# A change to a kernel

A Trainium2 kernel in Tile for eight cores. Each change is traced through the code before it is run; then its result is given, and at the end why.

## The inputs

From the reference program:

~~~python
kernel_name = 'mk_adaln_d1_jaxref_r4_cf851a'
_drawn_inputs = setup_float32
def setup_float32(seed: int=0):
    np.random.seed(seed)
    _w = jnp.asarray
    def _L0_attn_setup():
        import jax, jax.numpy as jnp
        import numpy as np
        B, SQ, H = (2, 512, 512)
        NH = 16
        HN = H // NH
        key = jax.random.key(0)
        ks = jax.random.split(key, 6)
        query = jax.random.normal(ks[0], (B, SQ, H), dtype=jnp.float32)
        k_in = jax.random.normal(ks[1], (B, SQ, H), dtype=jnp.float32)
        v_in = jax.random.normal(ks[2], (B, SQ, H), dtype=jnp.float32)
        Wqkv = jax.random.normal(ks[3], (3 * H, H), dtype=jnp.float32) * (1.0 / np.sqrt(H))
        Wproj = jax.random.normal(ks[4], (H, H), dtype=jnp.float32) * (1.0 / np.sqrt(H))
        bproj = jnp.zeros((H,), dtype=jnp.float32)
        return {'query': query, 'key': k_in, 'value': v_in, 'Wqkv': Wqkv, 'Wproj': Wproj, 'bproj': bproj}
    _L0_attn_in = _L0_attn_setup()
    def _L0_ffn_setup():
        import jax, jax.numpy as jnp
        import numpy as np
        B, S, D, H = (4, 512, 512, 2048)
        def fwht(x):
            orig_shape = x.shape
            n = orig_shape[-1]
            x = x.reshape(-1, n)
            h = 1
            while h < n:
                xb = x.reshape(-1, n // (2 * h), 2, h)
                a = xb[:, :, 0, :]
                b = xb[:, :, 1, :]
                x = jnp.stack([a + b, a - b], axis=2).reshape(-1, n)
                h *= 2
            scale = jnp.asarray(1.0 / np.sqrt(n), dtype=x.dtype)
            return (x * scale).reshape(orig_shape)
        key = jax.random.key(0)
        kx, k1, k2, k3 = jax.random.split(key, 4)
        x = jax.random.normal(kx, (B, S, D), dtype=jnp.float32)
        W1 = jax.random.normal(k1, (H, D), dtype=jnp.float32) * (1.0 / np.sqrt(D))
        W2 = jax.random.normal(k2, (D, H), dtype=jnp.float32) * (1.0 / np.sqrt(H))
        W3 = jax.random.normal(k3, (H, D), dtype=jnp.float32) * (1.0 / np.sqrt(D))
        return {'x': x, 'W1': W1, 'W2': W2, 'W3': W3}
    _L0_ffn_in = _L0_ffn_setup()
    _L0_c = _w((lambda *s: np.random.randn(*s).astype(np.float32) * 0.05)(2, 512))
    _L0_wmod = _w((lambda *s: np.random.randn(*s).astype(np.float32) * 0.05)(512, 6 * 512) * 512 ** (-0.5))
    _d = {'L0_attn_query': _L0_attn_in['query'], 'L0_attn_key': _L0_attn_in['key'], 'L0_attn_value': _L0_attn_in['value'], 'L0_attn_Wqkv': _L0_attn_in['Wqkv'], 'L0_attn_Wproj': _L0_attn_in['Wproj'], 'L0_attn_bproj': _L0_attn_in['bproj'], 'L0_ffn_W1': _L0_ffn_in['W1'], 'L0_ffn_W2': _L0_ffn_in['W2'], 'L0_ffn_W3': _L0_ffn_in['W3'], 'L0_c': _L0_c, 'L0_wmod': _L0_wmod}
    _x0 = _d['L0_attn_query']
    _d['L0_attn_query'] = jax.random.normal(jax.random.fold_in(jax.random.key(0), 1), (2, 2048, 512), dtype=_x0.dtype)
    del _x0
    return _d
def setup_float32(seed=0):
    import zlib
    import numpy as np
    out = dict(_drawn_inputs(seed))
    spreads = {'L0_attn_bproj': (0.0, 1.191)}
    factors = {'L0_attn_Wqkv': 3.951, 'L0_attn_Wproj': 3.93}
    for name, (base, spread) in spreads.items():
        noise = np.random.default_rng([zlib.crc32(name.encode()), seed]).standard_normal(out[name].shape)
        drawn = base * np.exp(spread * noise) if base else spread * noise
        out[name] = jnp.asarray(drawn.astype(out[name].dtype))
    for name, factor in factors.items():
        out[name] = (out[name] * factor).astype(out[name].dtype)
    return out
def setup_inputs():
    return {k: jnp.asarray(v).astype(jnp.bfloat16) for k, v in setup_float32(0).items()}
~~~

## The kernel

This version passes the check below.

~~~python
import contextlib
import numpy as np
import ml_dtypes
import concourse.bass as bass
import concourse.tile as tile
from concourse import mybir
BF = mybir.dt.bfloat16
F32 = mybir.dt.float32
AF = mybir.ActivationFunctionType
ALU = mybir.AluOpType
ET = mybir.EngineType
GROUPS = [list(range(8))]
NORM = 1.0 / float(np.sqrt(32.0))
SHIFT = 62.0
EPS = 1e-5
PIECES = [(0, 64), (512, 64), (1024, 64), (1536, 32), (1792, 32)]
PIECE_OF = [0, 0, 1, 1, 2, 2, 3, 4]
LAST_QC = (1, 3, 5, 6, 7)
def input_shard_spec():
    eight = ("core_a", "core_b", "hbm")
    return {
        "L0_ffn_W1": (eight, None),
        "L0_ffn_W3": (eight, None),
        "L0_ffn_W2": (eight, None),
        "L0_attn_Wproj": (eight, None),
    }
def _hadamard(n):
    h = np.ones((1, 1), np.float32)
    while h.shape[0] < n:
        h = np.block([[h, h], [h, -h]])
    return h
def kernel(tc, ins, outs):
    nc = tc.nc
    out = outs[0]
    x = ins["L0_attn_query"]
    xf = x[:, :, :].rearrange("b t d -> (b t) d")
    wqkv = ins["L0_attn_Wqkv"]
    wmod = ins["L0_wmod"]
    cin = ins["L0_c"]
    ident_d = nc.inline_tensor(np.eye(128, dtype=np.float32).astype(ml_dtypes.bfloat16), "ident_const")
    had_d = nc.inline_tensor(_hadamard(128).astype(ml_dtypes.bfloat16), "had_const")
    pid = nc.partition_id()
    b_own = pid // 4
    half = (pid // 2) % 2
    par = pid % 2
    with contextlib.ExitStack() as st:
        const = st.enter_context(tc.sbuf_pool(name="const", bufs=1))
        work = st.enter_context(tc.sbuf_pool(name="work", bufs=2))
        ppool = st.enter_context(tc.sbuf_pool(name="ppool", bufs=2))
        psum = st.enter_context(tc.psum_pool(name="psum", bufs=1))
        pv = {}
        spool = [None, None]
        rot = [["MA", "MB"], 0]
        held = [None]
        def open_phase(name, banks):
            if spool[0] is not None:
                spool[1].close()
            spool[1] = contextlib.ExitStack()
            spool[0] = spool[1].enter_context(tc.psum_pool(name=name, bufs=1))
            rot[0] = banks
            rot[1] = 0
        slow = {}
        last = [None]
        now = [0]
        def mtile(shape, dtype, name):
            banks = rot[0]
            order = [banks[(rot[1] + i) % len(banks)] for i in range(len(banks))]
            order = [t for t in order if t != held[0]]
            tag = next((t for t in order if slow.get(t, 0) <= now[0]), order[0])
            rot[1] = banks.index(tag) + 1
            last[0] = tag
            slow.pop(tag, None)
            return (psum if tag in ("MA", "MB") else spool[0]).tile(shape, dtype, name=name, tag=tag)
        def hold():
            held[0] = last[0]
        def release():
            held[0] = None
        st.callback(lambda: spool[1].close())
        open_phase("psA", ["MA", "MC"])
        xb = [const.tile([128, 8, 512], BF, name=f"xb{i}", tag="og", bufs=2) for i in range(2)]
        wm = [const.tile([128, 4, 512], BF, name=f"wm{i}", tag="fw", bufs=2) for i in range(2)]
        wmr = const.tile([128, 4, 256], BF, name="wmr")
        call = const.tile([12, 128], BF, name="call")
        ident = const.tile([128, 128], BF, name="ident")
        had = const.tile([128, 128], BF, name="had")
        bp = const.tile([1, 512], BF, name="bp")
        xr = const.tile([128, 5, 512], BF, name="xr")
        def load_x(eng, n0, n):
            eng.dma_start(
                out=xb[n0 // 8][:, n0 % 8 : n0 % 8 + n, :],
                in_=xf[bass.ds(b_own * 2048 + 128 * n0, 128 * n), :].rearrange("(n p) d -> p n d", p=128),
            )
        load_x(nc.sync, 0, 2)
        load_x(nc.scalar, 2, 2)
        nc.gpsimd.dma_start(out=call[0:4, :], in_=cin[bass.ds(b_own, 1), :].rearrange("b (k p) -> (b k) p", p=128))
        nc.gpsimd.dma_start(out=call[4:12, :], in_=cin[:, :].rearrange("b (k p) -> (b k) p", p=128))
        nc.gpsimd.dma_start(out=ident[:], in_=ident_d[:, :])
        for i in range(2):
            nc.scalar.dma_start(
                out=wm[i][:], in_=wmod[:, 512 * i : 512 * i + 512].rearrange("(k p) n -> p k n", p=128)
            )
        WT = const.tile([128, 4, 4, 96], BF, name="WT")
        base = (half * 8 + par) * 96
        for i in range(4):
            nc.sync.dma_start_transpose(out=WT[:, :, i, :], in_=wqkv[bass.ds(base + 192 * i, 96), :])
        load_x(nc.sync, 4, 4)
        load_x(nc.sync, 8, 4)
        load_x(nc.sync, 12, 4)
        mhalf = const.tile([128, 4], F32, name="mhalf")
        nc.vector.memset(mhalf[:], -0.5)
        Vaug = const.tile([128, 16, 4, 33], BF, name="Vaug")
        nc.vector.memset(Vaug[:, :, :, 32:33], 1.0)
        ones = const.tile([1, 128], BF, name="ones")
        nc.vector.memset(ones[:], 1.0)
        warm = const.tile([128, 512], BF, name="warm")
        nc.vector.memset(warm[:], 0.0)
        hT = const.tile([128, 4, 2048], BF, name="hT")
        mv = const.tile([128, 16, 2], F32, name="mv")
        KT = const.tile([128, 2048], BF, name="KT")
        QT = const.tile([128, 2048], BF, name="QT")
        WR = const.tile([128, 4, 3, 128], BF, name="WR")
        sT = const.tile([128, 12], BF, name="sT")
        msc = const.tile([128, 8], F32, name="msc")
        def pe_warm(n):
            wt = psum.tile([128, 512], F32, name="wt", tag="PV")
            for _ in range(n):
                nc.tensor.matmul(wt[:], warm[:, 0:128], warm[:], start=True, stop=True)
        xns = {}
        def ln_chunk(j):
            xc = xb[j // 2][:, 4 * (j % 2) : 4 * (j % 2) + 4, :]
            xn = work.tile([128, 4, 512], BF, name="xn")
            stt = work.tile([128, 4, 6], F32, name="stt")
            ve = work.tile([128, 4], F32, name="ve")
            rs = work.tile([128, 4], F32, name="rs")
            for t in range(4):
                nc.vector.bn_stats(stt[:, t, :], xc[:, t, :])
                nc.vector.bn_aggr(mv[:, 4 * j + t, :], stt[:, t, :])
                yield
            nc.vector.tensor_scalar(ve[:], mv[:, 4 * j : 4 * j + 4, 1], EPS, None, op0=ALU.add)
            nc.gpsimd.tensor_tensor(rs[:], ve[:], mhalf[:], ALU.pow)
            yield
            for t in range(4):
                n = 4 * j + t
                nc.vector.tensor_scalar(
                    xn[:, t, :], xc[:, t, :], mv[:, n, 0:1], rs[:, t : t + 1], op0=ALU.subtract, op1=ALU.mult
                )
                if t % 2:
                    yield
            xns[j] = xn
        def h_chunk(j, engs):
            xn = xns.pop(j)
            for c2 in range(2):
                T = mtile([128, 2, 512], BF, "T")
                for c in range(2):
                    ch = 2 * c2 + c
                    for t in range(4):
                        nc.tensor.transpose(
                            T[:, c, 128 * t : 128 * t + 128], xn[:, t, 128 * ch : 128 * ch + 128], ident[:]
                        )
                    if c == 0:
                        hold()
                        yield ("c", 512)
                release()
                for c in range(2):
                    ch = 2 * c2 + c
                    o = hT[:, ch, 512 * j : 512 * j + 512]
                    if engs[ch] == "a":
                        nc.scalar.activation(
                            out=o, in_=T[:, c, :], func=AF.Identity, scale=msc[:, 4 + ch : 5 + ch], bias=msc[:, ch : ch + 1]
                        )
                    else:
                        nc.vector.tensor_scalar(
                            o, T[:, c, :], msc[:, 4 + ch : 5 + ch], msc[:, ch : ch + 1], op0=ALU.mult, op1=ALU.add
                        )
                yield ("c", 512)
        def mod_own():
            th = const.tile([12, 128], F32, name="th")
            nc.scalar.activation(out=th[:], in_=call[:], func=AF.Tanh, scale=0.5)
            sl = const.tile([12, 128], F32, name="sl")
            slb = const.tile([12, 128], BF, name="slb")
            nc.vector.scalar_tensor_tensor(sl[:], th[:], 1.0, call[:], op0=ALU.add, op1=ALU.mult)
            nc.vector.tensor_scalar(slb[:], sl[:], 0.5, None, op0=ALU.mult)
            yield
            ps_c = mtile([128, 12], BF, "ps_c")
            nc.tensor.transpose(ps_c[:], slb[:], ident[0:12, 0:12])
            nc.vector.tensor_copy(sT[:], ps_c[:])
            yield
            ps_m = mtile([128, 8], F32, "ps_m")
            for m in range(8):
                for k in range(4):
                    nc.tensor.matmul(
                        ps_m[:, m : m + 1],
                        wm[m // 4][:, k, 128 * (m % 4) : 128 * (m % 4) + 128],
                        sT[:, k : k + 1],
                        start=(k == 0),
                        stop=(k == 3),
                    )
            nc.vector.tensor_copy(msc[:, 0:4], ps_m[:, 0:4])
            nc.vector.tensor_scalar(msc[:, 4:8], ps_m[:, 4:8], 1.0, None, op0=ALU.add)
        def reorder_w():
            for t, eng in ((1, nc.scalar), (0, nc.gpsimd), (2, nc.scalar)):
                o = WR[:, :, t, :].rearrange("p c (i d) -> p c i d", i=4)
                i = WT[:, :, :, 32 * t : 32 * t + 32]
                if eng is nc.scalar:
                    eng.copy(o, i)
                else:
                    eng.tensor_copy(o, i)
        W13s = const.tile([128, 2, 4, 256], BF, name="W13s")
        W2s = const.tile([128, 16, 64], BF, name="W2s")
        Wps = const.tile([128, 4, 64], BF, name="Wps")
        W13 = const.tile([128, 8, 2, 4, 256], BF, name="W13")
        W2g = const.tile([128, 8, 16, 64], BF, name="W2g")
        PM = const.tile([128, 8, 512], BF, name="PM")
        pms = const.tile([128, 512], BF, name="pms")
        ga = const.tile([128, 512], F32, name="ga")
        gb = const.tile([128, 512], F32, name="gb")
        cb1 = const.tile([128, 512], F32, name="cb1")
        sb = const.tile([128, 512], F32, name="sb")
        def broadcast(dst, src, pattern="R p f -> S p R f", stream=None):
            with tc.collective(replica_groups=GROUPS, shared_outs=[dst], sems=1, stream=stream) as cc:
                inc = cc.remote_dma_broadcast_einops(dst, src, remote_sem=cc.sems[0], repeat=pattern)
                cc.wait_inc(cc.sems[0], inc, acquire=[dst])
        def weights_load():
            nc.sync.dma_start_transpose(out=W2s[:], in_=ins["L0_ffn_W2"][:, :])
            nc.sync.dma_start_transpose(out=Wps[:], in_=ins["L0_attn_Wproj"][:, :])
            nc.sync.dma_start_transpose(out=W13s[:, 0], in_=ins["L0_ffn_W1"][:, :])
            nc.sync.dma_start_transpose(out=W13s[:, 1], in_=ins["L0_ffn_W3"][:, :])
            nc.sync.dma_start(out=had[:], in_=had_d[:, :])
            nc.sync.dma_start(
                out=wmr[:], in_=wmod[:, bass.ds(pid * 256 + 1024, 256)].rearrange("(k p) n -> p k n", p=128)
            )
            nc.sync.dma_start(out=bp[:], in_=ins["L0_attn_bproj"][:].unsqueeze(0))
            for p, (q0, T) in enumerate(PIECES):
                for b in range(2):
                    nc.sync.dma_start(out=xr[64 * b : 64 * b + T, p, :], in_=x[b, bass.ds(pid * T + q0, T), :])
        W2h = const.tile([128, 16, 64], BF, name="W2h")
        had16 = [None]
        def weights_gp():
            srep = const.tile([128, 4, 2, 64], BF, name="srep")
            cur = W2s
            for s in range(4):
                h = 1 << s
                nxt = const.tile([128, 16, 64], BF if s == 3 else F32, name=f"fw{s}", tag="fw", bufs=2)
                cv = cur[:].rearrange("p (a two h) d -> p a two h d", two=2, h=h)
                nv = nxt[:].rearrange("p (a two h) d -> p a two h d", two=2, h=h)
                nc.gpsimd.tensor_tensor(nv[:, :, 0], cv[:, :, 0], cv[:, :, 1], ALU.add)
                yield
                nc.gpsimd.tensor_tensor(nv[:, :, 1], cv[:, :, 0], cv[:, :, 1], ALU.subtract)
                yield
                cur = nxt
            had16[0] = (srep, cur)
            for k in range(4):
                nc.gpsimd.tensor_copy(srep[:, k, 0, :], sT[:, 4 + k : 5 + k].to_broadcast([128, 64]))
                nc.gpsimd.tensor_copy(srep[:, k, 1, :], sT[:, 8 + k : 9 + k].to_broadcast([128, 64]))
            nc.gpsimd.tensor_copy(pms[:, 0:256], Wps[:].rearrange("p a b -> p (a b)"))
            yield
        def weights_pe():
            srep, cur = had16[0]
            ps_r = mtile([128, 256], F32, "ps_r")
            for k in range(4):
                nc.tensor.matmul(ps_r[:], srep[:, k, :, :], wmr[:, k, :], start=(k == 0), stop=(k == 3))
            nc.vector.tensor_copy(pms[:, 256:512], ps_r[:])
            yield ("c", 1024)
            for hh in range(2):
                ps_h = mtile([128, 8, 64], F32, "ps_h")
                nc.tensor.matmul(ps_h[:], had[:], cur[:, 8 * hh : 8 * hh + 8, :], start=True, stop=True)
                nc.vector.tensor_copy(W2h[:, 8 * hh : 8 * hh + 8, :], ps_h[:])
                yield ("c", 512)
            broadcast(PM[:], pms[:])
            broadcast(
                W13[:].rearrange("p r a b c -> p r (a b c)"), W13s[:].rearrange("p a b c -> p (a b c)")
            )
            broadcast(W2g[:].rearrange("p r a b -> p r (a b)"), W2h[:].rearrange("p a b -> p (a b)"))
        def weights_post():
            mods = PM[:, :, 256:512].rearrange("p (m h) f -> p m h f", h=2)
            def guard(dst, m):
                sg = work.tile([128, 512], F32, name="sg", tag="tA")
                d = dst[:].rearrange("p (h f) -> p h f", h=2)
                s_ = sg[:].rearrange("p (h f) -> p h f", h=2)
                nc.vector.tensor_scalar(s_, mods[:, m], 0.0, 0.5, op0=ALU.is_ge, op1=ALU.subtract)
                nc.vector.scalar_tensor_tensor(d, mods[:, m], -1.0, mods[:, m], op0=ALU.mult, op1=ALU.max)
                nc.vector.scalar_tensor_tensor(d, d, 0.25, s_, op0=ALU.max, op1=ALU.mult)
            guard(ga, 0)
            guard(gb, 3)
            nc.gpsimd.tensor_copy(sb[:].rearrange("p (h f) -> p h f", h=2), mods[:, 1])
            nc.gpsimd.tensor_scalar(
                cb1[:].rearrange("p (h f) -> p h f", h=2), mods[:, 2], 1.0, None, op0=ALU.add
            )
        def proj_t(t, j, dst):
            for ch in range(4):
                nc.tensor.matmul(
                    dst, WR[:, ch, t, :], hT[:, ch, 512 * j : 512 * j + 512], start=(ch == 0), stop=(ch == 3)
                )
        def k_chunk(j, dst, eng=None):
            proj_t(1, j, dst)
            if eng == "a":
                nc.scalar.copy(KT[:, 512 * j : 512 * j + 512], dst)
            else:
                nc.vector.tensor_copy(KT[:, 512 * j : 512 * j + 512], dst)
        def q_chunk(j, dst, eng=None):
            proj_t(0, j, dst)
            nc.vector.tensor_copy(QT[:, 512 * j : 512 * j + 512], dst)
        def v_chunk(j, dst, eng=None):
            for t in range(4):
                n = 4 * j + t
                for ch in range(4):
                    nc.tensor.matmul(
                        dst[:, 128 * t : 128 * t + 128],
                        hT[:, ch, 128 * n : 128 * n + 128],
                        WR[:, ch, 2, :],
                        start=(ch == 0),
                        stop=(ch == 3),
                    )
            o = Vaug[:, 4 * j : 4 * j + 4, :, 0:32]
            i = dst.rearrange("p (t h d) -> p t h d", t=4, h=4)
            if eng == "a":
                nc.scalar.copy(o, i)
            else:
                nc.vector.tensor_copy(o, i)
        hids = {T: const.tile([128, 16, 2, 64], BF, name=f"hid{T}") for T in (64, 32)}
        units = [
            (qc, ktp, h) for j in range(4) for qc in range(2) for ktp in (2 * j, 2 * j + 1) for h in range(4)
        ]
        units += [(qc, ktp, h) for qc in range(2, 8) for ktp in range(8) for h in range(4)]
        NA = 32
        groups = [units[2 * i : 2 * i + 2] for i in range(NA)]
        i = 2 * NA
        while i < len(units):
            n = 3 if len(groups) % 2 == 0 else 2
            groups.append(units[i : i + n])
            i += n
        rstat = const.tile([128, 2, 8], F32, name="rstat")
        nc.vector.memset(rstat[:], 1.0)
        send = [const.tile([128, 8, 64], BF, name=f"send{J}") for J in range(5)]
        recv = [const.tile([128, 8, 64], BF, name=f"recv{J}") for J in range(5)]
        P_tiles = {}
        def emit_qk(g):
            us = groups[g]
            tag = f"S{g % 2}"
            S = spool[0].tile([128, len(us), 512], F32, name=tag, tag=tag)
            for kk in range(2):
                for u, (qc, ktp, h) in enumerate(us):
                    kt = 2 * ktp + kk
                    nc.tensor.matmul(
                        S[:, u, 256 * kk : 256 * kk + 256],
                        KT[32 * h : 32 * h + 32, 128 * kt : 128 * kt + 128],
                        QT[32 * h : 32 * h + 32, 256 * qc : 256 * qc + 256],
                        start=True,
                        stop=True,
                    )
            P = ppool.tile([128, len(us), 512], BF, name=f"P{g % 2}")
            nc.scalar.activation(out=P[:], in_=S[:], func=AF.Exp, scale=NORM, bias=-SHIFT)
            P_tiles[g] = P
        def emit_pv(g):
            P = P_tiles.pop(g)
            done = []
            for u, (qc, ktp, h) in enumerate(groups[g]):
                if ktp == 0 and h == 0:
                    pv[qc] = psum.tile([128, 2, 4, 33], F32, name="PV", tag="MB" if qc == 1 else "PV")
                for kk in range(2):
                    for qb in range(2):
                        kt = 2 * ktp + kk
                        nc.tensor.matmul(
                            pv[qc][:, qb, h, :],
                            P[:, u, 256 * kk + 128 * qb : 256 * kk + 128 * qb + 128],
                            Vaug[:, kt, h, :],
                            start=(kt == 0 and h == 0 and qb == 0),
                            stop=(kt == 15 and h == 3 and qb == 1),
                            skip_group_check=True,
                        )
                if ktp == 7 and h == 3:
                    finish_pv(qc)
                    done.append(qc)
            return done
        norm_ctx = {}
        def finish_pv(qc):
            p = pv.pop(qc)
            rl = work.tile([128, 8], F32, name="rl")
            nc.vector.reciprocal(rl[:], p[:, :, :, 32].rearrange("p a b -> p (a b)"))
            ctx = work.tile([128, 2, 4, 32], BF, name="ctx")
            nc.vector.tensor_tensor(
                ctx[:].rearrange("p a b d -> p (a b) d"),
                p[:, :, :, 0:32].rearrange("p a b d -> p (a b) d"),
                rl[:].unsqueeze(2).to_broadcast([128, 8, 32]),
                ALU.mult,
            )
            nc.vector.tensor_tensor(rstat[:, 0, :], rstat[:, 0, :], rl[:], ALU.max)
            nc.vector.tensor_tensor(rstat[:, 1, :], rstat[:, 1, :], rl[:], ALU.min)
            norm_ctx[qc] = ctx
        def finish_qc(qc):
            ctx = norm_ctx.pop(qc)
            pt = mtile([128, 256], BF, "pt")
            for qb in range(2):
                nc.tensor.transpose(
                    pt[:, 128 * qb : 128 * qb + 128], ctx[:, qb].rearrange("p h d -> p (h d)"), ident[:]
                )
            p = PIECE_OF[qc]
            if PIECES[p][1] == 64:
                o, i = send[p][:, 4 * (qc % 2) : 4 * (qc % 2) + 4, :], pt[:].rearrange("p (s t) -> p s t", s=4)
            else:
                o, i = send[p][:, :, 0:32], pt[:].rearrange("p (s t) -> p s t", s=8)
            nc.vector.tensor_copy(o, i)
            if qc in LAST_QC:
                with tc.collective(replica_groups=GROUPS, shared_outs=[recv[p][:]], sems=1) as cc:
                    inc = cc.remote_dma_broadcast_einops(
                        recv[p][:], send[p][:], remote_sem=cc.sems[0], rearrange="R p S f -> S p R f"
                    )
                    cc.wait_inc(cc.sems[0], inc, acquire=[recv[p][:]])
        x2s, h2s = {}, {}
        def ffn_a(J):
            m0 = mtile([128, 512], F32, "m0")
            for ch in range(4):
                nc.tensor.matmul(
                    m0[:],
                    recv[J][:, 2 * ch : 2 * ch + 2, :],
                    PM[:, :, 64 * ch : 64 * ch + 64],
                    start=(ch == 0),
                    stop=False,
                )
                hold()
                yield ("c", 512)
            release()
            nc.tensor.matmul(m0[:], ones[:], bp[:], start=False, stop=True)
            t0 = work.tile([128, 512], F32, name="t0", tag="tA")
            x2 = work.tile([128, 512], F32, name="x2", bufs=3)
            nc.vector.tensor_tensor(t0[:], m0[:], ga[:], ALU.mult)
            nc.vector.scalar_tensor_tensor(x2[:], t0[:], 2.0, xr[:, J, :], op0=ALU.mult, op1=ALU.add)
            s6 = work.tile([128, 6], F32, name="s6")
            m2 = work.tile([128, 2], F32, name="m2")
            nc.vector.bn_stats(s6[:], x2[:])
            nc.vector.bn_aggr(m2[:], s6[:])
            v2 = work.tile([128, 1], F32, name="v2")
            r2 = work.tile([128, 1], F32, name="r2")
            nc.vector.tensor_scalar(v2[:], m2[:, 1:2], EPS, None, op0=ALU.add)
            nc.gpsimd.tensor_tensor(r2[:], v2[:], mhalf[:, 0:1], ALU.pow)
            t1 = work.tile([128, 512], F32, name="t1", tag="tA")
            h2 = work.tile([128, 512], BF, name="h2", bufs=3)
            nc.vector.scalar_tensor_tensor(t1[:], x2[:], m2[:, 0:1], cb1[:], op0=ALU.subtract, op1=ALU.mult)
            nc.vector.scalar_tensor_tensor(h2[:], t1[:], r2[:], sb[:], op0=ALU.mult, op1=ALU.add)
            x2s[J], h2s[J] = x2, h2
            yield ("c", 512)
        def ffn_b(J, slot):
            yield ("until", slot)
            x2, h2 = x2s.pop(J), h2s.pop(J)
            T = PIECES[J][1]
            mt = mtile([128, 4, 2, 64], BF, "mt")
            for ch in range(4):
                nc.tensor.transpose(
                    mt[:, ch].rearrange("p b t -> p (b t)"), h2[:, 128 * ch : 128 * ch + 128], ident[:]
                )
            h2T = work.tile([128, 4, 2 * T], BF, name="h2T", tag=f"h2T{T}", bufs=1)
            nc.vector.tensor_copy(h2T[:].rearrange("p c (b t) -> p c b t", b=2), mt[:, :, :, 0:T])
            yield ("wait", 1)
            hid = hids[T]
            for i in range(4):
                for w in range(2):
                    dst = mtile([128, 4, 2 * T], F32, ("mg", "mu")[w])
                    hold()
                    for q in range(4):
                        for ch in range(4):
                            nc.tensor.matmul(
                                dst[:, q, :],
                                W13[:, 2 * i + q // 2, w, ch, 128 * (q % 2) : 128 * (q % 2) + 128],
                                h2T[:, ch, :],
                                start=(ch == 0),
                                stop=(ch == 3),
                            )
                        if q < 3:
                            yield ("c", 8 * T)
                    if w == 0:
                        slow[held[0]] = now[0] + 2
                    release()
                    if w == 0:
                        tt = work.tile([128, 4, 2 * T], F32, name="tt", tag="tt", bufs=2)
                        uu = work.tile([128, 4, 2 * T], F32, name="uu", tag="uu", bufs=2)
                        nc.scalar.activation(out=tt[:], in_=dst[:], func=AF.Tanh, scale=0.5)
                        nc.vector.scalar_tensor_tensor(uu[:], tt[:], 1.0, dst[:], op0=ALU.add, op1=ALU.mult)
                    else:
                        nc.vector.tensor_tensor(
                            hid[:, 4 * i : 4 * i + 4, :, 0:T],
                            uu[:].rearrange("p q (b t) -> p q b t", b=2),
                            dst[:].rearrange("p q (b t) -> p q b t", b=2),
                            ALU.mult,
                        )
                    yield ("c", 8 * T)
            yield ("wait", 1)
            mo = mtile([128, 512], F32, "mo")
            hold()
            for o in range(16):
                nc.tensor.matmul(
                    mo[:],
                    hid[:, o].rearrange("p b t -> p (b t)"),
                    W2g[:, :, o, :],
                    start=(o == 0),
                    stop=(o == 15),
                )
                if o < 15:
                    yield ("c", 512)
            release()
            t2 = work.tile([128, 512], F32, name="t2", tag="tA")
            ob = work.tile([128, 512], BF, name="ob")
            nc.vector.tensor_tensor(t2[:], mo[:], gb[:], ALU.mult)
            nc.vector.scalar_tensor_tensor(
                ob[:], t2[:], 1.0 / float(np.sqrt(2048.0)), x2[:], op0=ALU.mult, op1=ALU.add
            )
            g_ = const.tile([128, 8, 512], BF, name="og", tag="og", bufs=2)
            q0 = PIECES[J][0]
            if T == 64:
                broadcast(g_[:], ob[:], stream="out")
            else:
                for b in range(2):
                    broadcast(g_[64 * b : 64 * b + T], ob[64 * b : 64 * b + T], stream="out")
            for b in range(2):
                nc.sync.dma_start(
                    out=out[b, q0 : q0 + 8 * T, :].rearrange("(R t) d -> t R d", R=8),
                    in_=g_[64 * b : 64 * b + T, :, :],
                )
            yield ("c", 512)
        def chunk(j):
            yield from h_chunk(j, "vvvv")
            yield ("wait", 1)
            dst = mtile([128, 512], F32, "mk")
            k_chunk(j, dst[:])
            yield ("c", 2048)
            dst = mtile([128, 512], F32, "mv")
            v_chunk(j, dst[:])
            yield ("c", 2048)
        def q_filler(j):
            q_chunk(j, mtile([128, 512], F32, "mq")[:])
            yield ("c", 2048)
        with tc.manual_schedule(engines={ET.PE, ET.Activation, ET.DVE, ET.Pool}):
            fillers = []
            events = []
            credit = [0.0]
            blocked = [0]
            def dummy(cols):
                w_ = mtile([128, 512], F32, "wd")
                while cols > 0:
                    nc.tensor.matmul(w_[:], warm[:, 0:128], warm[:], start=True, stop=True)
                    cols -= 512
            def fill(slot, budget, floor=0):
                got = 0
                credit[0] = min(credit[0] + budget, budget)
                while fillers and credit[0] > 0 and slot >= blocked[0]:
                    try:
                        kind, v = next(fillers[0])
                    except StopIteration:
                        fillers.pop(0)
                        continue
                    if kind == "wait":
                        blocked[0] = slot + v
                    elif kind == "until":
                        blocked[0] = v
                    else:
                        credit[0] -= v
                        got += v
                if got + 256 <= floor:
                    dummy(floor - got)
            def start_ffn(p):
                blocked[0] = 0
                fillers.insert(0, ffn_a(p))
                fillers.append(ffn_b(p, now[0] + 6))
            def drain(gen):
                for _ in gen:
                    pass
            def weave(gen, other):
                for v in gen:
                    for o in other:
                        next(o, None)
                    yield v
                drain(other[0])
            mo_ = mod_own()
            l0 = ln_chunk(0)
            for t in (send[3], send[4], hids[32]):
                nc.vector.memset(t[:], 0.0)
            nc.vector.memset(xr[:, 3:5, :], 0.0)
            for _ in range(3):
                next(l0)
            next(mo_)
            next(l0)
            next(l0)
            pe_warm(30)
            next(mo_)
            drain(l0)
            drain(mo_)
            reorder_w()
            l1 = ln_chunk(1)
            for i, _ in enumerate(h_chunk(0, "avav")):
                if i % 2:
                    pe_warm(3 * i - 1)
                    next(l1, None)
                    next(l1, None)
            S0 = spool[0].tile([128, 2, 512], F32, name="S0", tag="S0")
            S1 = spool[0].tile([128, 2, 512], F32, name="S1", tag="S1")
            k_chunk(0, mtile([128, 512], F32, "mk")[:], "a")
            q_chunk(0, S0[:, 0, :])
            v_chunk(0, S1[:, 0, :], "a")
            weights_load()
            drain(l1)
            wg = weights_gp()
            LAG = 2
            cur = None
            for g in range(len(groups) + LAG):
                now[0] = g
                if g < len(groups):
                    if g == NA + 2:
                        weights_post()
                    if g == NA:
                        open_phase("psB", ["MA", "MB"])
                    if g < NA and g % 8 == 0:
                        if cur is not None:
                            for f in fillers:
                                drain(f)
                            fillers.clear()
                        j = g // 8 + 1
                        if j < 3:
                            cur = weave(chunk(j), [ln_chunk(j + 1), wg])
                            fillers.append(cur)
                        elif j == 3:
                            drain(wg)
                            cur = chunk(j)
                            fillers.append(cur)
                        else:
                            cur = None
                            fillers.append(weights_pe())
                            fillers.append(q_filler(1))
                    emit_qk(g)
                first = g >= LAG and any(u[1] == 0 and u[2] == 0 and u[0] > 1 for u in groups[g - LAG])
                if first:
                    fill(g, 1100, 512)
                if g >= LAG:
                    for qc in emit_pv(g - LAG):
                        events.append((g + 2, finish_qc, qc))
                        if qc in LAST_QC:
                            events.append((g + 5, start_ffn, PIECE_OF[qc]))
                        if qc in (2, 4):
                            fillers.insert(0, q_filler(qc // 2 + 1))
                for e in [e for e in events if e[0] <= g]:
                    events.remove(e)
                    e[1](e[2])
                if g >= 2 and not first:
                    fill(g, 1000 if g < NA else 1100, 0 if g < NA else 512)
            open_phase("psC", ["MA", "MB", "X0", "X1", "X2", "X3", "X4"])
            assert [e[1] for e in sorted(events, key=lambda e: e[0])] == [finish_qc, start_ffn]
            finish_qc(7)
            rest = [f for f in fillers]
            work_left = (v for f in rest for v in f)
            got = 0
            for kind, v in work_left:
                got += v if kind == "c" else 0
                if got > 6000:
                    break
            for _ in ffn_a(4):
                pass
            for _ in work_left:
                pass
            for kind, v in ffn_b(4, 0):
                if kind == "wait":
                    dummy(512 * 2)
~~~

## The check

Each version is built for the chip and then run in the instruction-level simulator with its race detector on. The run must end, and the outputs must be finite and agree with the reference within bounds. A version can fail by a data race, a semaphore race, a deadlock, NaN or inf, wrong values, a read of memory that it has not written, or a refusal by the build. The simulator fills memory that was never written with NaN and refuses most reads of bytes that still belong to an earlier tile. Tile gives a tile its slot at its first write; tiles of one tag take their slots in the order in which the code first writes them, while other ready work may be reordered; a deadlock over slots is found when the kernel is built. The race detector takes semaphore waits and drains, with what follows from them, as order. Queue order serves between TensorE's matmuls and transposes, except in the row-tile case below; on another engine it does not order a compute instruction's write after an earlier compute instruction's read, whatever the distance. It also counts as data races, when nothing orders them, two engines on one PSUM bank and 32-partition quadrant, reads included; two matmuls from different row tiles of one tiling mode into one bank and quadrant; and two Pool instructions in which different Q7 cores both read or both write the same 16 partitions, the cores being counted from each operand's start partition. A wait on an engine's compute instruction covers its earlier compute instructions. Most reads of SBUF or PSUM bytes last written under another tensor's name are refused, padding included.

## Change 1, to the kernel above

~~~diff
--- before.py
+++ after.py
@@ -62,6 +62,7 @@
         slow = {}
         last = [None]
         now = [0]
+        pending = {}
         def mtile(shape, dtype, name):
             banks = rot[0]
             order = [banks[(rot[1] + i) % len(banks)] for i in range(len(banks))]
@@ -70,6 +71,8 @@
             rot[1] = banks.index(tag) + 1
             last[0] = tag
             slow.pop(tag, None)
+            if tag in pending:
+                pending.pop(tag)()
             return (psum if tag in ("MA", "MB") else spool[0]).tile(shape, dtype, name=name, tag=tag)
         def hold():
             held[0] = last[0]
@@ -351,11 +354,13 @@
             P = ppool.tile([128, len(us), 512], BF, name=f"P{g % 2}")
             nc.scalar.activation(out=P[:], in_=S[:], func=AF.Exp, scale=NORM, bias=-SHIFT)
             P_tiles[g] = P
-        def emit_pv(g):
+        def emit_pv(g, between):
             P = P_tiles.pop(g)
             done = []
             for u, (qc, ktp, h) in enumerate(groups[g]):
                 if ktp == 0 and h == 0:
+                    if qc > 1:
+                        between()
                     pv[qc] = psum.tile([128, 2, 4, 33], F32, name="PV", tag="MB" if qc == 1 else "PV")
                 for kk in range(2):
                     for qb in range(2):
@@ -465,16 +470,23 @@
                                 start=(ch == 0),
                                 stop=(ch == 3),
                             )
+                        if w == 1 and q == 1:
+                            if mtag in pending:
+                                pending.pop(mtag)()
                         if q < 3:
                             yield ("c", 8 * T)
                     if w == 0:
                         slow[held[0]] = now[0] + 2
+                        last_tag = held[0]
                     release()
                     if w == 0:
                         tt = work.tile([128, 4, 2 * T], F32, name="tt", tag="tt", bufs=2)
                         uu = work.tile([128, 4, 2 * T], F32, name="uu", tag="uu", bufs=2)
                         nc.scalar.activation(out=tt[:], in_=dst[:], func=AF.Tanh, scale=0.5)
-                        nc.vector.scalar_tensor_tensor(uu[:], tt[:], 1.0, dst[:], op0=ALU.add, op1=ALU.mult)
+                        mtag = last_tag
+                        def gate(uu=uu, tt=tt, mg=dst):
+                            nc.vector.scalar_tensor_tensor(uu[:], tt[:], 1.0, mg[:], op0=ALU.add, op1=ALU.mult)
+                        pending[mtag] = gate
                     else:
                         nc.vector.tensor_tensor(
                             hid[:, 4 * i : 4 * i + 4, :, 0:T],
@@ -625,11 +637,12 @@
                             fillers.append(weights_pe())
                             fillers.append(q_filler(1))
                     emit_qk(g)
-                first = g >= LAG and any(u[1] == 0 and u[2] == 0 and u[0] > 1 for u in groups[g - LAG])
-                if first:
-                    fill(g, 1100, 512)
+                filled = []
+                def between():
+                    filled.append(1)
+                    fill(now[0], 1100, 512)
                 if g >= LAG:
-                    for qc in emit_pv(g - LAG):
+                    for qc in emit_pv(g - LAG, between):
                         events.append((g + 2, finish_qc, qc))
                         if qc in LAST_QC:
                             events.append((g + 5, start_ffn, PIECE_OF[qc]))
@@ -638,7 +651,7 @@
                 for e in [e for e in events if e[0] <= g]:
                     events.remove(e)
                     e[1](e[2])
-                if g >= 2 and not first:
+                if g >= 2 and not filled:
                     fill(g, 1000 if g < NA else 1100, 0 if g < NA else 512)
             open_phase("psC", ["MA", "MB", "X0", "X1", "X2", "X3", "X4"])
             assert [e[1] for e in sorted(events, key=lambda e: e[0])] == [finish_qc, start_ffn]
~~~

### Trace

1. The hunks in order.
- Hunk 1 adds the dict `pending`, keyed by PSUM tag.
- Hunk 2 makes `mtile` run and drop a pending closure of the chosen tag before it makes the new tile.
- Hunk 3 gives `emit_pv` a callback, called before a new `PV` tile when `qc > 1`.
- Hunk 4 (`ffn_b`) moves the DVE op that forms `uu` out of the w=0 pass into a closure stored under `mtag`. It runs at q=1 of the w=1 pass, or earlier from `mtile`. It touches tags `tt`, `uu` and the mg bank.
- Hunks 5 and 6 replace `first` by `between`/`filled`, so that `fill(..., 1100, 512)` runs inside `emit_pv`.

2. Is `uu` always written before its read? The reader is the `hid` multiply at the end of w=1. The q loop passes q=1 before it, with `if mtag in pending: pending.pop(mtag)()`. If the key is absent, `mtile` has already run the closure. `mtag` is set in every w=0 pass before w=1 uses it. The closure binds `uu`, `tt` and `mg` through default arguments, so rebinding `dst` to the mu tile cannot redirect it. Every path emits the write first.

3. Can the mg bank be handed out again before the gate reads it? Every user of MA, MB or X* goes through `mtile`, except `pv[1]` in MB. Its last use is `finish_pv(1)` at g=33, and the first ffn event is at g=38. `mtile` runs the gate before `.tile(...)`, so the new tile's first matmul follows the gate in the code. This rests on `mtag` being the real tag of mg, taken from `held[0]` at the end of w=0.

4. Could `held[0]` be lost or changed at that point? `ffn_a` also calls `hold()` and `release()`, and `start_ffn` inserts it in front of a running `ffn_b`. If that fell inside a w=0 pass, `last_tag` would be None and `mtile` would not recognise the bank. The slots must be counted.
- There are 32 groups of two, then 192 units in alternating threes and twos: 77 groups, 109 in all.
- qc=1 ends in group 31, qc=3 in 57, qc=5 in 82, qc=6 in 95, qc=7 in 108.
- With LAG=2 and the `g + 5` event, `start_ffn` falls at g=38, 64, 89 and 102. The last would be 113, past the loop's end at g=110.

5. First trips, with credit capped at 1100 per slot and 512 per yield.
- g=38 and 39 run `ffn_a(0)`. `ffn_b(0)` waits until 44, writes mt, then waits one slot.
- g=45: i=0, w=0, q=0..2, credit -436.
- g=46 (the `between` call, group 44 holding unit 32): q=3, gate stored, mu q=0, credit -360. Then `q_filler(2)` is put in front.
- g=47: `q_filler` calls `mtile`. The mu bank is held, so mg's bank is the only choice although `slow` marks it. `pending.pop(tag)()` emits the gate, then mq is written.
- g=49: mu q=1 finds no pending key.
This is the tightest reuse, and the pop in `mtile` handles it.

6. Middle trips.
- g=50 to 61: i=1 to 3 finish; at 61 the wait comes.
- g=62 and 63 run mo up to o=4. At g=64 `ffn_a(1)` intrudes while mo is held, not mg. mo ends at g=71; no `mtile` call can take its bank in between, since `finish_qc(4)` comes at 74 and each slot does enough to avoid `dummy`.
- `ffn_b(1)`: g=72 does i=0, w=0, q=0..2. `q_filler(3)` runs at 73 without a hold, and the dummy at 74 excludes the held bank. The end of w=0 is at 75 with `held[0]` intact. i=3, w=1 ends at g=88.
- g=89: `ffn_a(2)` intrudes between the last mu and mo, with nothing held.

7. Last trips.
- `ffn_b(1)` ends at g=98, in `between`. `ffn_b(2)` does w=0 from g=99 and ends it at 100; at 101 mu q=1 runs the gate and q=2 follows.
- g=102: `ffn_a(3)` intrudes while mu is held, and takes the other bank, whose gate has run. It ends at 104, where mu q=3 follows at once, with no `mtile` between.
- g=110: i=2, w=0 ends, gate pending, mu q=0 held. `open_phase("psC")` closes only psB; mg is in MA or MB of `psum`, which stays open. `finish_qc(7)` skips the held and slow banks, or would run the gate.
- The tail takes 12 yields: mu q=1, q=2 and its end, i=3 with eight, mo o=0. `ffn_a(4)` thus intrudes in mo again.
- `ffn_b(3)` and then `ffn_b(4)` run without an intruder.
So no w=0 pass loses its hold, and `mtag` is never None. Step 3 stands.

8. Can the later gate make a cycle? Engine order is fixed on PE, ACT, DVE and Pool by `manual_schedule`. The gate needs mg's matmuls and the Tanh, both earlier in the code. Whatever sits before it on DVE (such as `finish_pv` or a QT copy) needs only earlier code. A new matmul in mg's bank needs the gate, which step 3 puts earlier. Tags `tt` and `uu` with `bufs=2` are first written in i order, and each earlier gate is emitted before the next i's Tanh. All edges point back in the code, so no cycle forms.

9. Can the gate collide in PSUM? The Trainium skill's PSUM page says two engines on one bank and quadrant at once is an error, reads included. The ACT read of mg feeds `tt`, which the gate reads, so those two are ordered. mu's matmuls write a different tile, and two live tiles never share a bank. The gate has one PSUM input and one SBUF input, as before, so it is a legal VectorE instruction under the same page.

10. What of the fill inside `emit_pv`? The condition `ktp == 0 and h == 0 and qc > 1` is that of `first`, so it is called at the same g (34, 46, 59, 72, 85, 98), and `filled` prevents a second fill. At 46, 72 and 98 it comes after the previous qc's remaining matmuls, and where that qc ends in the same group, after `finish_pv`. Events are still appended afterwards. `P` was taken from its dict, but its tile stays live until its last matmul; with `bufs=2` the P that takes its slot is first written in a later `emit_qk`. The new `PV` tile is made after the fill and waits for the DVE reads of `finish_pv`, already emitted. The PE accumulation in `PV` uses its own bank, which filler matmuls never enter. `between` is defined before its call, and `emit_pv` has one caller.

11. Weighing: the riskiest new access is the deferred read of mg after `release()`. It is closed by `pending.pop(tag)()` in `mtile` together with the slot count showing that `held[0]` is right at every w=0 end. Values are unchanged, since only issue positions move. A slip in the slot count, giving a None tag and a possible cycle, is the remaining doubt. The forecast is a pass.

Verdict before the run: it passes the check (chance of passing: 90 in 100).

### Result

The version passed the check.

## Why change 1 passed

A near version deadlocked:

~~~text
concourse.bass_interp.DeadlockException: Deadlock detected!
Tile mq_1482 (needed by I-1483, InstMatmult from kernel.py::291) is waiting for a slot of tag 'MA' of pool 'psum' (bufs=1); all of that tag's slots are held by mg_1414.
If the tiles on a line above must be live at the same time, raise bufs= for their tag or give some of them another tag.
Core 0, ins I-1484, InstMatmult from kernel.py::291 deadlocked waiting for instruction I-1483, InstMatmult from kernel.py::291 to start in instruction I-1484
Core 0, ins I-1485, InstMatmult from kernel.py::291 deadlocked waiting for instruction I-1484, InstMatmult from kernel.py::291 to start in instruction I-1485
[cut]
~~~

From that version to this one:

~~~diff
--- before.py
+++ after.py
@@ -63,4 +63,5 @@
         last = [None]
         now = [0]
+        pending = {}
         def mtile(shape, dtype, name):
             banks = rot[0]
@@ -71,4 +72,6 @@
             last[0] = tag
             slow.pop(tag, None)
+            if tag in pending:
+                pending.pop(tag)()
             return (psum if tag in ("MA", "MB") else spool[0]).tile(shape, dtype, name=name, tag=tag)
         def hold():
@@ -469,9 +472,11 @@
                             )
                         if w == 1 and q == 1:
-                            nc.vector.scalar_tensor_tensor(uu[:], tt[:], 1.0, mg[:], op0=ALU.add, op1=ALU.mult)
+                            if mtag in pending:
+                                pending.pop(mtag)()
                         if q < 3:
                             yield ("c", 8 * T)
                     if w == 0:
                         slow[held[0]] = now[0] + 2
+                        last_tag = held[0]
                     release()
                     if w == 0:
@@ -479,5 +484,8 @@
                         uu = work.tile([128, 4, 2 * T], F32, name="uu", tag="uu", bufs=2)
                         nc.scalar.activation(out=tt[:], in_=dst[:], func=AF.Tanh, scale=0.5)
-                        mg = dst
+                        mtag = last_tag
+                        def gate(uu=uu, tt=tt, mg=dst):
+                            nc.vector.scalar_tensor_tensor(uu[:], tt[:], 1.0, mg[:], op0=ALU.add, op1=ALU.mult)
+                        pending[mtag] = gate
                     else:
                         nc.vector.tensor_tensor(
~~~

The riskiest moment is a bank changing hands between the Tanh on mg and the deferred `uu` op. At g=46, `ffn_b(0)` stores the gate and issues mu's q=0, then stops on credit. `emit_pv` has finished qc=2, so `q_filler(2)` is put in front. At g=47 mu's bank is held, so `mtile` must return mg's bank for mq. In this version `if tag in pending: pending.pop(tag)()` emits the read of mg before that new tile, so every dependency points back in the code.

In the near version the op stood only at `if w == 1 and q == 1`, after `q_filler`. The message says `mq_1482` waits for a slot of 'MA' held by `mg_1414`, for a matmul from kernel.py::291. mg's last reader was still to come, behind mq in code order. Under `manual_schedule`, the QT copy of mq precedes that read on DVE and itself needs mq's matmuls, which closes the cycle (likely; the message names the slot, not the DVE pair). That the pair arises at g=47 is the hand count, not run.

The deciding rule, from the message and the code: a bank of `bufs=1` can be taken only if the old tile's last reader can run before the new tile's first write.

On a chip. No chip run of this version is shown, and a pass in the simulator leaves that open.

The trace in hindsight. The forecast was right. Steps 3 and 5 decided it: the pop in `mtile` and the slot count that puts mq on mg's bank at g=47, the near version's failing pair.

Step 4 is false in "The last would be 113": group 108 is emitted at g=110, so the event is at 115, still past the loop.

Step 10 is false in "At 46, 72 and 98 it comes after the previous qc's remaining matmuls". Group 96 begins at qc=7's first unit, while group 57 holds qc=3's last unit and then qc=4's first, so the slots are 46, 59 and 72. Neither slip bears on the result.

The pass settles the doubt of step 11 about a None tag leading to a deadlock.

To carry over. When the last read of a `bufs=1` PSUM tile is moved later in a kernel with hand-ordered engines, find every point between its old and new place where the allocator can return that bank, and check that the read is emitted before the new tile's first write.
